# Overlapping the two batch halves: the next half's prologue moved into the tail of the current half on all five engines, with the first MLP layer split

A Trainium2 kernel in raw Bass, reviewed for correctness before it was run.

## The reference

~~~python
import numpy as np
import jax
import jax.numpy as jnp
def _softmax(x, axis=-1):
    return jax.nn.softmax(x, axis=axis)
def _gelu(x):
    return jax.nn.gelu(x, approximate=True)
def _silu(x):
    return jax.nn.silu(x)
def _sigmoid(x):
    return jax.nn.sigmoid(x)
def _layernorm(x, axis=-1, eps=1e-05):
    m = jnp.mean(x, axis=axis, keepdims=True)
    v = jnp.var(x, axis=axis, keepdims=True)
    return (x - m) / jnp.sqrt(v + eps)
def _scatter_add(tgt, idx, src, axis=0):
    return tgt.at[idx].add(src)
def _segment_sum(src, seg, n):
    return jax.ops.segment_sum(src, seg, n)
kernel_name = 'mk_dlrm_tower_d1_rec_r8_616f02'
def setup_inputs(seed: int=0):
    np.random.seed(seed)
    _w = jnp.asarray
    def _rec_inputs():
        import jax
        import jax.numpy as jnp
        _tk = jax.random.key(seed)
        dense_ctx = jax.random.normal(jax.random.fold_in(_tk, 190), (2048, 16), jnp.float32)
        ids = jnp.stack([jax.random.randint(jax.random.fold_in(_tk, 200 + f), (2048,), 0, v, jnp.int32) for f, v in enumerate([1250, 1000, 1250, 125000, 1250, 12500, 1000, 1000, 1250, 125000, 1250, 125000, 12500, 12500, 12500, 1250, 1000, 12500, 12500, 1000, 12500, 1250, 1000, 1250, 1000, 1000, 1000, 1250, 1250, 1000, 1000, 1000, 1000, 1250, 1250, 1250, 1250, 1250, 1000, 1250])], axis=1)
        tbl_0 = 0.05 * jax.random.normal(jax.random.fold_in(_tk, 500 + 0), (1250, 64), jnp.float32)
        tbl_1 = 0.05 * jax.random.normal(jax.random.fold_in(_tk, 500 + 1), (1000, 64), jnp.float32)
        tbl_2 = 0.05 * jax.random.normal(jax.random.fold_in(_tk, 500 + 2), (1250, 64), jnp.float32)
        tbl_3 = 0.05 * jax.random.normal(jax.random.fold_in(_tk, 500 + 3), (125000, 64), jnp.float32)
        tbl_4 = 0.05 * jax.random.normal(jax.random.fold_in(_tk, 500 + 4), (1250, 64), jnp.float32)
        tbl_5 = 0.05 * jax.random.normal(jax.random.fold_in(_tk, 500 + 5), (12500, 64), jnp.float32)
        tbl_6 = 0.05 * jax.random.normal(jax.random.fold_in(_tk, 500 + 6), (1000, 64), jnp.float32)
        tbl_7 = 0.05 * jax.random.normal(jax.random.fold_in(_tk, 500 + 7), (1000, 64), jnp.float32)
        tbl_8 = 0.05 * jax.random.normal(jax.random.fold_in(_tk, 500 + 8), (1250, 64), jnp.float32)
        tbl_9 = 0.05 * jax.random.normal(jax.random.fold_in(_tk, 500 + 9), (125000, 64), jnp.float32)
        tbl_10 = 0.05 * jax.random.normal(jax.random.fold_in(_tk, 500 + 10), (1250, 64), jnp.float32)
        tbl_11 = 0.05 * jax.random.normal(jax.random.fold_in(_tk, 500 + 11), (125000, 64), jnp.float32)
        tbl_12 = 0.05 * jax.random.normal(jax.random.fold_in(_tk, 500 + 12), (12500, 64), jnp.float32)
        tbl_13 = 0.05 * jax.random.normal(jax.random.fold_in(_tk, 500 + 13), (12500, 64), jnp.float32)
        tbl_14 = 0.05 * jax.random.normal(jax.random.fold_in(_tk, 500 + 14), (12500, 64), jnp.float32)
        tbl_15 = 0.05 * jax.random.normal(jax.random.fold_in(_tk, 500 + 15), (1250, 64), jnp.float32)
        tbl_16 = 0.05 * jax.random.normal(jax.random.fold_in(_tk, 500 + 16), (1000, 64), jnp.float32)
        tbl_17 = 0.05 * jax.random.normal(jax.random.fold_in(_tk, 500 + 17), (12500, 64), jnp.float32)
        tbl_18 = 0.05 * jax.random.normal(jax.random.fold_in(_tk, 500 + 18), (12500, 64), jnp.float32)
        tbl_19 = 0.05 * jax.random.normal(jax.random.fold_in(_tk, 500 + 19), (1000, 64), jnp.float32)
        tbl_20 = 0.05 * jax.random.normal(jax.random.fold_in(_tk, 500 + 20), (12500, 64), jnp.float32)
        tbl_21 = 0.05 * jax.random.normal(jax.random.fold_in(_tk, 500 + 21), (1250, 64), jnp.float32)
        tbl_22 = 0.05 * jax.random.normal(jax.random.fold_in(_tk, 500 + 22), (1000, 64), jnp.float32)
        tbl_23 = 0.05 * jax.random.normal(jax.random.fold_in(_tk, 500 + 23), (1250, 64), jnp.float32)
        tbl_24 = 0.05 * jax.random.normal(jax.random.fold_in(_tk, 500 + 24), (1000, 64), jnp.float32)
        tbl_25 = 0.05 * jax.random.normal(jax.random.fold_in(_tk, 500 + 25), (1000, 64), jnp.float32)
        tbl_26 = 0.05 * jax.random.normal(jax.random.fold_in(_tk, 500 + 26), (1000, 64), jnp.float32)
        tbl_27 = 0.05 * jax.random.normal(jax.random.fold_in(_tk, 500 + 27), (1250, 64), jnp.float32)
        tbl_28 = 0.05 * jax.random.normal(jax.random.fold_in(_tk, 500 + 28), (1250, 64), jnp.float32)
        tbl_29 = 0.05 * jax.random.normal(jax.random.fold_in(_tk, 500 + 29), (1000, 64), jnp.float32)
        tbl_30 = 0.05 * jax.random.normal(jax.random.fold_in(_tk, 500 + 30), (1000, 64), jnp.float32)
        tbl_31 = 0.05 * jax.random.normal(jax.random.fold_in(_tk, 500 + 31), (1000, 64), jnp.float32)
        tbl_32 = 0.05 * jax.random.normal(jax.random.fold_in(_tk, 500 + 32), (1000, 64), jnp.float32)
        tbl_33 = 0.05 * jax.random.normal(jax.random.fold_in(_tk, 500 + 33), (1250, 64), jnp.float32)
        tbl_34 = 0.05 * jax.random.normal(jax.random.fold_in(_tk, 500 + 34), (1250, 64), jnp.float32)
        tbl_35 = 0.05 * jax.random.normal(jax.random.fold_in(_tk, 500 + 35), (1250, 64), jnp.float32)
        tbl_36 = 0.05 * jax.random.normal(jax.random.fold_in(_tk, 500 + 36), (1250, 64), jnp.float32)
        tbl_37 = 0.05 * jax.random.normal(jax.random.fold_in(_tk, 500 + 37), (1250, 64), jnp.float32)
        tbl_38 = 0.05 * jax.random.normal(jax.random.fold_in(_tk, 500 + 38), (1000, 64), jnp.float32)
        tbl_39 = 0.05 * jax.random.normal(jax.random.fold_in(_tk, 500 + 39), (1250, 64), jnp.float32)
        _rk = jax.random.fold_in(_tk, 7)
        W_top1 = 0.0354441 * jax.random.normal(jax.random.fold_in(_tk, 801), (796, 512), jnp.float32)
        W_top2 = 0.0441942 * jax.random.normal(jax.random.fold_in(_tk, 802), (512, 256), jnp.float32)
        W_top3 = 0.0625 * jax.random.normal(jax.random.fold_in(_tk, 803), (256, 1), jnp.float32)
        b_top1 = jnp.zeros((512,), jnp.float32)
        b_top2 = jnp.zeros((256,), jnp.float32)
        return (dense_ctx, ids, tbl_0, tbl_1, tbl_2, tbl_3, tbl_4, tbl_5, tbl_6, tbl_7, tbl_8, tbl_9, tbl_10, tbl_11, tbl_12, tbl_13, tbl_14, tbl_15, tbl_16, tbl_17, tbl_18, tbl_19, tbl_20, tbl_21, tbl_22, tbl_23, tbl_24, tbl_25, tbl_26, tbl_27, tbl_28, tbl_29, tbl_30, tbl_31, tbl_32, tbl_33, tbl_34, tbl_35, tbl_36, tbl_37, tbl_38, tbl_39, W_top1, b_top1, W_top2, b_top2, W_top3)
    dense_ctx, ids, tbl_0, tbl_1, tbl_2, tbl_3, tbl_4, tbl_5, tbl_6, tbl_7, tbl_8, tbl_9, tbl_10, tbl_11, tbl_12, tbl_13, tbl_14, tbl_15, tbl_16, tbl_17, tbl_18, tbl_19, tbl_20, tbl_21, tbl_22, tbl_23, tbl_24, tbl_25, tbl_26, tbl_27, tbl_28, tbl_29, tbl_30, tbl_31, tbl_32, tbl_33, tbl_34, tbl_35, tbl_36, tbl_37, tbl_38, tbl_39, W_top1, b_top1, W_top2, b_top2, W_top3 = _rec_inputs()
    def _L0_rec_setup():
        import jax, jax.numpy as jnp
        import numpy as np
        B, N, E = (1024, 40, 64)
        P = N * (N - 1) // 2
        def _pair_indices(n):
            row, col = ([], [])
            for i in range(n - 1):
                for j in range(i + 1, n):
                    row.append(i)
                    col.append(j)
            return (np.asarray(row), np.asarray(col))
        key = jax.random.key(seed)
        k1, k2 = jax.random.split(key)
        inputs = jax.random.normal(k1, (B, N, E), dtype=jnp.float32)
        std = float(np.sqrt(2.0 / (E + E)))
        param = jax.random.normal(k2, (E, P, E), dtype=jnp.float32) * std
        return {'inputs': inputs, 'param': param}
    _L0_rec_all = _L0_rec_setup()
    _L0_rec_in = {k: v for k, v in _L0_rec_all.items() if k in ('param',)}
    del _L0_rec_all
    return {'dense_ctx': dense_ctx, 'ids': ids, 'tbl_0': tbl_0, 'tbl_1': tbl_1, 'tbl_2': tbl_2, 'tbl_3': tbl_3, 'tbl_4': tbl_4, 'tbl_5': tbl_5, 'tbl_6': tbl_6, 'tbl_7': tbl_7, 'tbl_8': tbl_8, 'tbl_9': tbl_9, 'tbl_10': tbl_10, 'tbl_11': tbl_11, 'tbl_12': tbl_12, 'tbl_13': tbl_13, 'tbl_14': tbl_14, 'tbl_15': tbl_15, 'tbl_16': tbl_16, 'tbl_17': tbl_17, 'tbl_18': tbl_18, 'tbl_19': tbl_19, 'tbl_20': tbl_20, 'tbl_21': tbl_21, 'tbl_22': tbl_22, 'tbl_23': tbl_23, 'tbl_24': tbl_24, 'tbl_25': tbl_25, 'tbl_26': tbl_26, 'tbl_27': tbl_27, 'tbl_28': tbl_28, 'tbl_29': tbl_29, 'tbl_30': tbl_30, 'tbl_31': tbl_31, 'tbl_32': tbl_32, 'tbl_33': tbl_33, 'tbl_34': tbl_34, 'tbl_35': tbl_35, 'tbl_36': tbl_36, 'tbl_37': tbl_37, 'tbl_38': tbl_38, 'tbl_39': tbl_39, 'W_top1': W_top1, 'b_top1': b_top1, 'W_top2': W_top2, 'b_top2': b_top2, 'W_top3': W_top3, 'L0_rec_param': _L0_rec_in['param']}
def reference(dense_ctx, ids, tbl_0, tbl_1, tbl_2, tbl_3, tbl_4, tbl_5, tbl_6, tbl_7, tbl_8, tbl_9, tbl_10, tbl_11, tbl_12, tbl_13, tbl_14, tbl_15, tbl_16, tbl_17, tbl_18, tbl_19, tbl_20, tbl_21, tbl_22, tbl_23, tbl_24, tbl_25, tbl_26, tbl_27, tbl_28, tbl_29, tbl_30, tbl_31, tbl_32, tbl_33, tbl_34, tbl_35, tbl_36, tbl_37, tbl_38, tbl_39, W_top1, b_top1, W_top2, b_top2, W_top3, L0_rec_param):
    import jax
    import jax.numpy as jnp
    def _L0_rec_ref(inputs, param):
        import jax, jax.numpy as jnp
        import numpy as np
        B, N, E = (1024, 40, 64)
        P = N * (N - 1) // 2
        def _pair_indices(n):
            row, col = ([], [])
            for i in range(n - 1):
                for j in range(i + 1, n):
                    row.append(i)
                    col.append(j)
            return (np.asarray(row), np.asarray(col))
        n = inputs.shape[1]
        rowidx, colidx = _pair_indices(n)
        p = inputs[:, rowidx]
        q = inputs[:, colidx]
        out = jnp.einsum('bie,fie,bif->bi', p, param, q)
        return out[:, None, :]
    e = jnp.stack([tbl_0[ids[:, 0]], tbl_1[ids[:, 1]], tbl_2[ids[:, 2]], tbl_3[ids[:, 3]], tbl_4[ids[:, 4]], tbl_5[ids[:, 5]], tbl_6[ids[:, 6]], tbl_7[ids[:, 7]], tbl_8[ids[:, 8]], tbl_9[ids[:, 9]], tbl_10[ids[:, 10]], tbl_11[ids[:, 11]], tbl_12[ids[:, 12]], tbl_13[ids[:, 13]], tbl_14[ids[:, 14]], tbl_15[ids[:, 15]], tbl_16[ids[:, 16]], tbl_17[ids[:, 17]], tbl_18[ids[:, 18]], tbl_19[ids[:, 19]], tbl_20[ids[:, 20]], tbl_21[ids[:, 21]], tbl_22[ids[:, 22]], tbl_23[ids[:, 23]], tbl_24[ids[:, 24]], tbl_25[ids[:, 25]], tbl_26[ids[:, 26]], tbl_27[ids[:, 27]], tbl_28[ids[:, 28]], tbl_29[ids[:, 29]], tbl_30[ids[:, 30]], tbl_31[ids[:, 31]], tbl_32[ids[:, 32]], tbl_33[ids[:, 33]], tbl_34[ids[:, 34]], tbl_35[ids[:, 35]], tbl_36[ids[:, 36]], tbl_37[ids[:, 37]], tbl_38[ids[:, 38]], tbl_39[ids[:, 39]]], axis=1)
    z = _L0_rec_ref(e, L0_rec_param)
    z = z.reshape(z.shape[0], -1)
    h = jnp.concatenate([z, dense_ctx], axis=1)
    h = jnp.maximum(h @ W_top1 + b_top1, 0.0)
    h = jnp.maximum(h @ W_top2 + b_top2, 0.0)
    y = h @ W_top3
    return y
_drawn_inputs = setup_inputs
def setup_inputs(seed=0):
    import zlib
    import numpy as np
    out = dict(_drawn_inputs(seed))
    spreads = {'b_top1': (0.0, 0.1), 'b_top2': (0.0, 0.1)}
    factors = {}
    for name, (base, spread) in spreads.items():
        noise = np.random.default_rng([zlib.crc32(name.encode()), seed]).standard_normal(out[name].shape)
        drawn = base * np.exp(spread * noise) if base else spread * noise
        out[name] = jnp.asarray(drawn.astype(out[name].dtype))
    for name, factor in factors.items():
        out[name] = (out[name] * factor).astype(out[name].dtype)
    return out
~~~

## The kernel before

This version passed the check below.

~~~python
from contextlib import ExitStack
import numpy as np
import concourse.bass as bass
from concourse import mybir
F32 = mybir.dt.float32
F32R = mybir.dt.float32r
I32 = mybir.dt.int32
ALU = mybir.AluOpType
ACT = mybir.ActivationFunctionType
P = 128
FIELDS = 40
E = 64
BATCH = 2048
HALVES = 2
HALF = BATCH // HALVES
BT = HALF // P
CH = 512
NCH = HALF // CH
DENSE = 16
H1, H2 = 512, 256
TILES = [(c, k) for c in range(FIELDS) for k in range((c + 1) // 2)]
PAIRS = FIELDS // 2
NT = len(TILES)
GROUP = 4
NG = NT // GROUP
SLOTS = 16
KT = -(-NT // (GROUP * SLOTS))
W_TILES = 4
NW = NT // W_TILES
NAT_SLOTS = 2
AHEAD = 8
GATHER_SEMS = NAT_SLOTS + AHEAD
U_SLOTS = 2
PROD_SLOTS = 8
Q_LEAD = 4
PAIR_LEAD = 2
RAW_SLOTS = 2
W_SLOTS = 4
WC = W_TILES * P // 2
Q_SLOTS = 3
DENSE_ROW = 104
LAST = KT - 1
DMA = 16
def pair_index(r, c):
    return r * (2 * FIELDS - 1 - r) // 2 + c - r - 1
def z_rows():
    rows = np.full((KT, P), -1)
    for i, (c, k) in enumerate(TILES):
        block, j = divmod(i, GROUP * SLOTS)
        slot, group = divmod(j, GROUP)
        for half in range(2):
            if 2 * k + half < c:
                rows[block, 32 * group + 2 * slot + half] = pair_index(2 * k + half, c)
    return rows
def build(nc, tables, ids, w_pairs, w1, b1, w2, b2, w3, dense_t, identity, shifted_ones, out):
    assert NT % GROUP == 0 and NT % W_TILES == 0 and NT % PROD_SLOTS == 0
    assert (FIELDS - 1) % Q_SLOTS == 0 and PAIRS == 2 * GATHER_SEMS and NW % W_SLOTS == 0 and NW % RAW_SLOTS == 0 and PROD_SLOTS == 2 * GROUP
    with ExitStack() as ctx:
        def sb(name, shape, dt=F32):
            return ctx.enter_context(nc.sbuf_tensor(name, shape, dt))
        def ps(name, shape):
            return ctx.enter_context(nc.psum_tensor(name, shape, F32))
        def sem(name):
            return ctx.enter_context(nc.semaphore(name))
        ids_sb = sb("ids_sb", [P, FIELDS * BT], I32)
        nat = sb("nat", [P, NAT_SLOTS, BT, 2, E])
        emb_t = sb("emb_t", [P, FIELDS // 2, HALF])
        q_parts = sb("q_parts", [P, Q_SLOTS, 2, HALF], F32R)
        w_raw = sb("w_raw", [P, RAW_SLOTS, WC])
        w_hi = sb("w_hi", [P, RAW_SLOTS, WC], F32R)
        w_lo = sb("w_lo", [P, RAW_SLOTS, WC], F32R)
        w_parts = sb("w_parts", [P, W_SLOTS, W_TILES * P], F32R)
        prod = sb("prod", [P, PROD_SLOTS, HALF])
        z_t = sb("z_t", [P, KT, HALF])
        w1_sb = sb("w1_sb", [P, KT, H1])
        w2_sb = sb("w2_sb", [P, H1 // P, H2])
        w3_sb = sb("w3_sb", [P, H2 // P])
        b1_sb = sb("b1_sb", [P, H1 // P])
        b2_sb = sb("b2_sb", [P, H2 // P])
        ident = sb("ident", [P, P])
        ones = sb("ones", [P, 62])
        h1 = [prod[:, 2 * n:2 * n + 2, :].rearrange("p a (m x) -> p (a m) x", x=CH) for n in range(NCH)]
        y_rows = [prod[0:1, 3 * NCH + n, 0:CH] for n in range(NCH)]
        h2 = [prod[:, 2 * NCH + n, :].rearrange("p (m x) -> p m x", x=CH) for n in range(NCH)]
        u = ps("u", [P, U_SLOTS, NCH, CH])
        e_ps = ps("e_ps", [P, HALF])
        z_ps = ps("z_ps", [P, NCH, CH])
        u_banks = u[:, :, :, :].rearrange("p s n x -> p (s n) x")
        consts_loaded = sem("consts_loaded")
        ids_loaded = sem("ids_loaded")
        mlp_weights_loaded = sem("mlp_weights_loaded")
        dense_loaded = sem("dense_loaded")
        gathered = [sem(f"gathered_{s}") for s in range(GATHER_SEMS)]
        w_raw_loaded = [sem(f"w_raw_loaded_{s}") for s in range(RAW_SLOTS)]
        slot_taken = sem("slot_taken")
        transposed = sem("transposed")
        emb_ready = sem("emb_ready")
        q_hi_ready = sem("q_hi_ready")
        q_lo_ready = sem("q_lo_ready")
        q_loaded = [sem(f"q_loaded_{s}") for s in range(Q_SLOTS)]
        w_hi_placed = sem("w_hi_placed")
        w_lo_ready = sem("w_lo_ready")
        w_lo_placed = [sem(f"w_lo_placed_{s}") for s in range(W_SLOTS)]
        u_ready = sem("u_ready")
        prod_ready = sem("prod_ready")
        summed = sem("summed")
        z_copied = sem("z_copied")
        pad_set = sem("pad_set")
        h1_ready = sem("h1_ready")
        h1_relu = sem("h1_relu")
        h2_ready = sem("h2_ready")
        h2_relu = sem("h2_relu")
        y_ready = sem("y_ready")
        y_copied = sem("y_copied")
        y_stored = sem("y_stored")
        block = ctx.enter_context(nc.Block())
        def first_tile(c):
            return sum((cc + 1) // 2 for cc in range(c))
        def gathered_rows(p):
            if NAT_SLOTS <= p < GATHER_SEMS:
                return emb_t[:, p + PAIRS - GATHER_SEMS, :].rearrange("p (t a e) -> p t a e", a=2, e=E)
            return nat[:, p % NAT_SLOTS, :, :, :]
        def split_step(c):
            return 4 if c >= 16 else 2 if c >= 8 else 1
        def split_at(c, n):
            step = split_step(c)
            first = first_tile(c) - Q_LEAD - (NCH - 1) * step
            return max(first - first % step, first_tile(c - 2)) + n * step
        def pair_at(p):
            return max(split_at(2 * p, 0) - PAIR_LEAD, 0)
        pairs_at = {i: [p for p in range(2, PAIRS) if pair_at(p) == i] for i in range(NT)}
        fields_at = {i: [(c, n) for c in range(4, FIELDS) for n in range(NCH) if split_at(c, n) == i]
                     for i in range(NT)}
        def own(c):
            return slice((c % 2) * E, (c % 2) * E + E)
        def q_loads(half, c):
            return half * ((FIELDS - 1) // Q_SLOTS) + (c - 1) // Q_SLOTS + 1
        @block.sync
        def _(sp):
            sp.dma_start(ident[:], identity).then_inc(consts_loaded, DMA)
            sp.dma_start(ones[:], shifted_ones).then_inc(consts_loaded, DMA)
            def load_w(half, lap, j):
                sp.wait_ge(w_lo_ready, lap * NW + max(j - RAW_SLOTS + 1, 0))
                sp.dma_start(w_raw[:, j % RAW_SLOTS, :], w_pairs[j]).then_inc(w_raw_loaded[j % RAW_SLOTS], DMA)
            def place_w_lo(half, lap, j):
                sp.wait_ge(w_lo_ready, lap * NW + j + 1)
                for part in range(2):
                    sp.dma_start(w_parts[E:P, j % W_SLOTS, part * WC:part * WC + WC].bitcast(F32),
                                 w_lo[part * E:part * E + E, j % RAW_SLOTS, :].bitcast(F32)
                                 ).then_inc(w_lo_placed[j % W_SLOTS], DMA)
            def load_q(half, lap, c):
                sp.wait_ge(q_lo_ready, lap * (FIELDS - 1) + c)
                sp.dma_start(q_parts[own(c + 1), c % Q_SLOTS, :, :].bitcast(F32),
                             q_parts[own(c), c % Q_SLOTS, :, :].bitcast(F32)).then_inc(q_loaded[c % Q_SLOTS], DMA)
            with sp.Fori(0, HALVES) as half:
                lap = half + 1
                for j in range(RAW_SLOTS):
                    load_w(half, lap, j)
                for j in range(RAW_SLOTS):
                    place_w_lo(half, lap, j)
                    load_w(half, lap, j + RAW_SLOTS)
                    if j == 0:
                        load_q(half, lap, 1)
                load_q(half, lap, 2)
                load_q(half, lap, 3)
                for i in range(NT):
                    j, at = divmod(i, W_TILES)
                    if at == 2 and j + RAW_SLOTS < NW:
                        place_w_lo(half, lap, j + RAW_SLOTS)
                    if at == 2 and j + 2 * RAW_SLOTS < NW:
                        load_w(half, lap, j + 2 * RAW_SLOTS)
                    for c, n in fields_at[i]:
                        if n == NCH - 1:
                            load_q(half, lap, c)
        @block.gpsimd
        def _(pool):
            with pool.Fori(0, HALVES) as half:
                lap = half + 1
                pool.wait_ge(transposed, lap * PAIRS)
                pool.dma_start(ids_sb[:], ids[bass.ds(half, 1)].rearrange("a p n -> (a p) n")
                               ).then_inc(ids_loaded, DMA)
                pool.wait_ge(ids_loaded, half * DMA + DMA)
                for p in range(PAIRS):
                    if p == NAT_SLOTS:
                        pool.wait_ge(prod_ready, lap * NT)
                    elif p >= GATHER_SEMS:
                        before = p - NAT_SLOTS if p >= GATHER_SEMS + NAT_SLOTS else p - GATHER_SEMS
                        pool.wait_ge(transposed, lap * PAIRS + before + 1)
                    pool.sem_inc(slot_taken, 1)
                    rows = gathered_rows(p)
                    for c in (2 * p, 2 * p + 1):
                        for t in range(BT):
                            col = c * BT + t
                            nc.gpsimd.indirect_dma_start(
                                out=rows[:, t, c % 2, :], out_offset=None, in_=tables[c],
                                in_offset=bass.IndirectOffsetOnAxis(ap=ids_sb[:, col:col + 1], axis=0),
                            ).then_inc(gathered[p % GATHER_SEMS], DMA)
        @block.scalar
        def _(act):
            act.sem_inc(emb_ready, PAIRS)
            act.sem_inc(q_hi_ready, FIELDS - 1)
            act.sem_inc(w_hi_placed, NW)
            act.sem_inc(z_copied, KT)
            act.sem_inc(h1_relu, NCH * H1 // P)
            act.sem_inc(h2_relu, NCH * H2 // P)
            act.sem_inc(y_copied, NCH)
            act.sem_inc(y_stored, NCH * DMA)
            act.wait_ge(ids_loaded, DMA)
            act.dma_start(w1_sb[:], w1).then_inc(mlp_weights_loaded, DMA)
            act.dma_start(w2_sb[:], w2).then_inc(mlp_weights_loaded, DMA)
            act.dma_start(w3_sb[:], w3).then_inc(mlp_weights_loaded, DMA)
            act.dma_start(b1_sb[:], b1).then_inc(mlp_weights_loaded, DMA)
            act.dma_start(b2_sb[:], b2).then_inc(mlp_weights_loaded, DMA)
            act.wait_ge(pad_set, 1)
            act.wait_ge(mlp_weights_loaded, 5 * DMA)
            def copy_pair(half, lap, p):
                act.wait_ge(transposed, lap * PAIRS + p + 1)
                if p == 0:
                    act.wait_ge(prod_ready, lap * NT)
                nc.scalar.activation(emb_t[:, p, :], e_ps[:], ACT.Copy).then_inc(emb_ready, 1)
            def hi_of_field(half, lap, c):
                act.wait_ge(emb_ready, lap * PAIRS + c // 2 + 1)
                act.wait_ge(u_ready, lap * NT + (first_tile(c - Q_SLOTS + 1) if c > Q_SLOTS else 0))
                nc.scalar.activation(q_parts[own(c), c % Q_SLOTS, 0, :], emb_t[own(c), c // 2, :], ACT.Copy
                                     ).then_inc(q_hi_ready, 1)
            def split_w(half, lap, j):
                raw = w_raw[:, j % RAW_SLOTS, :]
                act.wait_ge(w_raw_loaded[j % RAW_SLOTS], (half * (NW // RAW_SLOTS) + j // RAW_SLOTS + 1) * DMA)
                nc.scalar.activation(w_hi[:, j % RAW_SLOTS, :], raw, ACT.Copy)
                act.wait_ge(u_ready, lap * NT + max(j - W_SLOTS + 1, 0) * W_TILES)
                for part in range(2):
                    ins = nc.scalar.activation(w_parts[0:E, j % W_SLOTS, part * WC:part * WC + WC],
                                               raw[part * E:part * E + E, :], ACT.Copy)
                ins.then_inc(w_hi_placed, 1)
            def copy_z(half, lap, block_of_z):
                act.wait_ge(summed, lap * NG + min((block_of_z + 1) * SLOTS, NG))
                if block_of_z == 0:
                    act.wait_ge(h1_ready, lap * (NCH * H1 // P))
                rows = slice(0, DENSE_ROW if block_of_z == LAST else P)
                nc.scalar.activation(z_t[rows, block_of_z, :], z_ps[rows, :, :], ACT.Copy
                                     ).then_inc(z_copied, 1)
            with act.Fori(0, HALVES) as half:
                lap = half + 1
                split_w(half, lap, 0)
                copy_pair(half, lap, 0)
                hi_of_field(half, lap, 1)
                split_w(half, lap, 1)
                copy_pair(half, lap, 1)
                hi_of_field(half, lap, 2)
                hi_of_field(half, lap, 3)
                act.dma_start(z_t[DENSE_ROW:DENSE_ROW + DENSE, LAST, :],
                              dense_t[:, bass.ds(half * HALF, HALF)]).then_inc(dense_loaded, DMA)
                for i in range(NT):
                    if i % W_TILES == 0 and i // W_TILES + RAW_SLOTS < NW:
                        split_w(half, lap, i // W_TILES + RAW_SLOTS)
                    for p in pairs_at[i]:
                        copy_pair(half, lap, p)
                    for c, n in fields_at[i]:
                        if n == 0:
                            hi_of_field(half, lap, c)
                    g, at = divmod(i, GROUP)
                    if at == 3 and g >= 1 and g % SLOTS == 0:
                        copy_z(half, lap, g // SLOTS - 1)
                copy_z(half, lap, LAST)
                for n in range(NCH):
                    for m in range(H1 // P):
                        act.wait_ge(h1_ready, lap * (NCH * H1 // P) + n * (H1 // P) + m + 1)
                        nc.scalar.activation(h1[n][:, m, :], u_banks[:, m, :], ACT.Relu, bias=b1_sb[:, m:m + 1]
                                             ).then_inc(h1_relu, 1)
                    for m in range(H2 // P):
                        act.wait_ge(h2_ready, lap * (NCH * H2 // P) + n * (H2 // P) + m + 1)
                        nc.scalar.activation(h2[n][:, m, :], e_ps[:, m * CH:m * CH + CH], ACT.Relu,
                                             bias=b2_sb[:, m:m + 1]).then_inc(h2_relu, 1)
                    act.wait_ge(y_ready, lap * NCH + n + 1)
                    nc.scalar.activation(y_rows[n], z_ps[0:1, n, :], ACT.Copy).then_inc(y_copied, 1)
                    act.wait_ge(y_copied, lap * NCH + n + 1)
                    act.dma_start(out[:, bass.ds(half * HALF + n * CH, CH)], y_rows[n]).then_inc(y_stored, DMA)
            act.wait_ge(y_stored, (HALVES + 1) * NCH * DMA)
        @block.vector
        def _(dve):
            dve.sem_inc(q_lo_ready, FIELDS - 1)
            dve.sem_inc(w_lo_ready, NW)
            dve.sem_inc(prod_ready, NT)
            nc.vector.memset(z_t[96:P, LAST, :], 0.0).then_inc(pad_set, 1)
            def lo_of_field(half, lap, c, n):
                if n == 0:
                    dve.wait_ge(q_hi_ready, lap * (FIELDS - 1) + c)
                cols = slice(n * CH, n * CH + CH)
                ins = nc.vector.tensor_tensor(q_parts[own(c), c % Q_SLOTS, 1, cols], emb_t[own(c), c // 2, cols],
                                              q_parts[own(c), c % Q_SLOTS, 0, cols].bitcast(F32), ALU.subtract)
                if n == NCH - 1:
                    ins.then_inc(q_lo_ready, 1)
            def lo_of_w(half, lap, j):
                dve.wait_ge(w_hi_placed, lap * NW + j + 1)
                if j >= RAW_SLOTS:
                    i = j - RAW_SLOTS
                    dve.wait_ge(w_lo_placed[i % W_SLOTS], (half * (NW // W_SLOTS) + i // W_SLOTS + 1) * 2 * DMA)
                nc.vector.tensor_tensor(w_lo[:, j % RAW_SLOTS, :], w_raw[:, j % RAW_SLOTS, :],
                                        w_hi[:, j % RAW_SLOTS, :].bitcast(F32), ALU.subtract
                                        ).then_inc(w_lo_ready, 1)
            with dve.Fori(0, HALVES) as half:
                lap = half + 1
                for c in (1, 2, 3):
                    if c <= RAW_SLOTS:
                        lo_of_w(half, lap, c - 1)
                    for n in range(NCH):
                        lo_of_field(half, lap, c, n)
                for i, (c, k) in enumerate(TILES):
                    for split, n in fields_at[i]:
                        lo_of_field(half, lap, split, n)
                    if k == 0:
                        dve.wait_ge(emb_ready, lap * PAIRS + c // 2 + 1)
                    if i == 3 * NCH:
                        dve.wait_ge(y_stored, lap * NCH * DMA)
                    if i % GROUP == 0:
                        dve.wait_ge(summed, lap * NG + max(i // GROUP - 1, 0))
                    dve.wait_ge(u_ready, lap * NT + i + 1)
                    nc.vector.tensor_tensor(prod[:, i % PROD_SLOTS, :],
                                            u[:, i % U_SLOTS, :, :].rearrange("p n x -> p (n x)"),
                                            emb_t[:, k, :], ALU.mult).then_inc(prod_ready, 1)
                    if i % W_TILES == 1 and i // W_TILES + RAW_SLOTS < NW:
                        lo_of_w(half, lap, i // W_TILES + RAW_SLOTS)
        @block.tensor
        def _(pe):
            pe.sem_inc(transposed, PAIRS)
            pe.sem_inc(u_ready, NT)
            pe.sem_inc(summed, NG)
            pe.sem_inc(h1_ready, NCH * H1 // P)
            pe.sem_inc(h2_ready, NCH * H2 // P)
            pe.sem_inc(y_ready, NCH)
            pe.wait_ge(consts_loaded, 2 * DMA)
            def transpose_pair(half, lap, p):
                pe.wait_ge(gathered[p % GATHER_SEMS], (half * 2 + p // GATHER_SEMS + 1) * (2 * BT * DMA))
                pe.wait_ge(emb_ready, lap * PAIRS + p)
                if p == 0:
                    pe.wait_ge(h2_relu, lap * (NCH * H2 // P))
                for t in range(BT):
                    mm = nc.tensor.transpose(e_ps[:, t * P:t * P + P],
                                             gathered_rows(p)[:, t, :, :].rearrange("p a e -> p (a e)"), ident[:])
                mm.then_inc(transposed, 1)
            def contract(half, lap, i):
                c, k = TILES[i]
                j, at = divmod(i, W_TILES)
                if at == 0:
                    pe.wait_ge(w_hi_placed, lap * NW + j + 1)
                    pe.wait_ge(w_lo_placed[j % W_SLOTS], (half * (NW // W_SLOTS) + j // W_SLOTS + 1) * 2 * DMA)
                if k == 0:
                    pe.wait_ge(q_loaded[c % Q_SLOTS], q_loads(half, c) * DMA)
                pe.wait_ge(prod_ready, lap * NT + max(i - U_SLOTS + 1, 0))
                w = w_parts[:, j % W_SLOTS, at * P:at * P + P]
                for n in range(NCH):
                    cols = slice(n * CH, n * CH + CH)
                    nc.tensor.matmul(u[:, i % U_SLOTS, n, :], w, q_parts[:, c % Q_SLOTS, 0, cols],
                                     start=True, stop=False)
                    mm = nc.tensor.matmul(u[:, i % U_SLOTS, n, :], w, q_parts[:, c % Q_SLOTS, 1, cols],
                                          start=False, stop=True)
                mm.then_inc(u_ready, 1)
            def sum_group(half, lap, g, n):
                block_of_z, slot = divmod(g, SLOTS)
                if n == 0:
                    pe.wait_ge(prod_ready, lap * NT + GROUP * (g + 1))
                if n == 0 and slot == 0:
                    pe.wait_ge(z_copied, lap * KT + block_of_z)
                    if block_of_z == 0:
                        pe.wait_ge(y_copied, lap * NCH)
                last = slot == SLOTS - 1 or g == NG - 1
                for a in range(GROUP):
                    mm = nc.tensor.matmul(z_ps[32 * a:32 * a + 32, n, :], ones[:, 30 - 2 * slot:62 - 2 * slot],
                                          prod[:, (GROUP * g + a) % PROD_SLOTS, n * CH:n * CH + CH],
                                          start=(slot == 0), stop=last)
                if n == NCH - 1:
                    mm.then_inc(summed, 1)
            def mlp(half, lap):
                pe.wait_ge(mlp_weights_loaded, 5 * DMA)
                pe.wait_ge(z_copied, lap * KT + KT)
                pe.wait_ge(dense_loaded, half * DMA + DMA)
                pe.wait_ge(prod_ready, lap * NT + NT)
                pe.wait_ge(emb_ready, lap * PAIRS + PAIRS)
                for n in range(NCH):
                    cols = slice(n * CH, n * CH + CH)
                    for m in range(H1 // P):
                        if n >= 1:
                            pe.wait_ge(h1_relu, lap * (NCH * H1 // P) + (n - 1) * (H1 // P) + m + 1)
                        for j in range(KT):
                            mm = nc.tensor.matmul(u_banks[:, m, :], w1_sb[:, j, m * P:m * P + P],
                                                  z_t[:, j, cols], start=(j == 0), stop=(j == KT - 1))
                        mm.then_inc(h1_ready, 1)
                    for m in range(H2 // P):
                        if n >= 1:
                            pe.wait_ge(h2_relu, lap * (NCH * H2 // P) + (n - 1) * (H2 // P) + m + 1)
                        for j in range(H1 // P):
                            if m == 0:
                                pe.wait_ge(h1_relu, lap * (NCH * H1 // P) + n * (H1 // P) + j + 1)
                            mm = nc.tensor.matmul(e_ps[:, m * CH:m * CH + CH], w2_sb[:, j, m * P:m * P + P],
                                                  h1[n][:, j, :], start=(j == 0), stop=(j == H1 // P - 1))
                        mm.then_inc(h2_ready, 1)
                    for j in range(H2 // P):
                        pe.wait_ge(h2_relu, lap * (NCH * H2 // P) + n * (H2 // P) + j + 1)
                        mm = nc.tensor.matmul(z_ps[0:1, n, :], w3_sb[:, j:j + 1], h2[n][:, j, :],
                                              start=(j == 0), stop=(j == H2 // P - 1))
                    mm.then_inc(y_ready, 1)
            with pe.Fori(0, HALVES) as half:
                lap = half + 1
                transpose_pair(half, lap, 0)
                transpose_pair(half, lap, 1)
                for i in range(NT):
                    for p in pairs_at[i]:
                        transpose_pair(half, lap, p)
                    contract(half, lap, i)
                    g, at = divmod(i, GROUP)
                    if at % 2 == 1 and g >= 1:
                        sum_group(half, lap, g - 1, at // 2)
                for n in range(NCH):
                    sum_group(half, lap, NG - 1, n)
                mlp(half, lap)
def kernel(**inputs):
    import concourse.bacc as bacc
    from concourse.bass_utils import run_bass_kernel_spmd
    a = {k: np.ascontiguousarray(v) for k, v in inputs.items()}
    param = np.concatenate([a["L0_rec_param"], np.zeros((E, 1, E), np.float32)], axis=1)
    order = [pair_index(2 * k + h, c) if 2 * k + h < c else -1 for c, k in TILES for h in range(2)]
    w_pairs = param[:, order, :].reshape(E, NW, 2, WC).transpose(1, 2, 0, 3).reshape(NW, P, WC)
    rows = z_rows()
    w1_ext = np.concatenate([a["W_top1"], np.zeros((1, H1), np.float32)], axis=0)
    rows[LAST, DENSE_ROW:DENSE_ROW + DENSE] = FIELDS * (FIELDS - 1) // 2 + np.arange(DENSE)
    w1 = w1_ext[rows].transpose(1, 0, 2)
    shifted_ones = np.zeros((P, 62), np.float32)
    shifted_ones[:E, 30] = shifted_ones[E:, 31] = 1.0
    arrays = {f"tbl_{c}": a[f"tbl_{c}"] for c in range(FIELDS)}
    arrays |= {
        "ids": a["ids"].reshape(HALVES, BT, P, FIELDS).transpose(0, 2, 3, 1).reshape(HALVES, P, FIELDS * BT),
        "w_pairs": w_pairs,
        "w1": w1,
        "b1": a["b_top1"].reshape(H1 // P, P).T,
        "w2": a["W_top2"].reshape(H1 // P, P, H2).transpose(1, 0, 2),
        "b2": a["b_top2"].reshape(H2 // P, P).T,
        "w3": a["W_top3"].reshape(H2 // P, P).T,
        "dense_t": a["dense_ctx"].T,
        "identity": np.eye(P, dtype=np.float32),
        "shifted_ones": shifted_ones,
    }
    nc = bacc.Bacc("TRN2", target_bir_lowering=False, num_devices=1)
    feeds, aps = {}, {}
    for name, array in arrays.items():
        array = np.ascontiguousarray(array)
        feeds[f"in_{name}"] = array
        aps[name] = nc.dram_tensor(f"in_{name}", array.shape, mybir.dt.from_np(array.dtype),
                                   kind="ExternalInput").ap()
    out = nc.dram_tensor("y", (1, BATCH), F32, kind="ExternalOutput").ap()
    tables = [aps.pop(f"tbl_{c}") for c in range(FIELDS)]
    build(nc, tables, out=out, **aps)
    r = run_bass_kernel_spmd(nc, [feeds], core_ids=[0])
    return r.results[0]["y"].reshape(BATCH, 1)
~~~

## The change

The kernel handles 2048 rows as two halves, and each half used to begin with a serial prologue of id load, first gathers, two transposes, and weight and field splits. The change moves that prologue into a `start` helper on SP, Pool, ACT and DVE, called once before the loop and again late in each trip for the next half, so it overlaps the last group sum and the MLP. The tensor engine's `finish` weaves the next half's first two transposes in with first-layer matmuls that do not yet need the last z block. A third, all-zero id row feeds the prologue that follows the last half.

~~~diff
--- before.py
+++ after.py
@@ -151,19 +151,21 @@
             def load_q(half, lap, c):
                 sp.wait_ge(q_lo_ready, lap * (FIELDS - 1) + c)
                 sp.dma_start(q_parts[own(c + 1), c % Q_SLOTS, :, :].bitcast(F32),
                              q_parts[own(c), c % Q_SLOTS, :, :].bitcast(F32)).then_inc(q_loaded[c % Q_SLOTS], DMA)
+            def start(half, lap):
+                for j in range(RAW_SLOTS):
+                    load_w(half, lap, j)
+                load_q(half, lap, 1)
+                place_w_lo(half, lap, 0)
+                load_w(half, lap, RAW_SLOTS)
+                load_q(half, lap, 2)
+                place_w_lo(half, lap, 1)
+                load_w(half, lap, RAW_SLOTS + 1)
+                load_q(half, lap, 3)
+            start(0, 1)
             with sp.Fori(0, HALVES) as half:
                 lap = half + 1
-                for j in range(RAW_SLOTS):
-                    load_w(half, lap, j)
-                for j in range(RAW_SLOTS):
-                    place_w_lo(half, lap, j)
-                    load_w(half, lap, j + RAW_SLOTS)
-                    if j == 0:
-                        load_q(half, lap, 1)
-                load_q(half, lap, 2)
-                load_q(half, lap, 3)
                 for i in range(NT):
                     j, at = divmod(i, W_TILES)
                     if at == 2 and j + RAW_SLOTS < NW:
                         place_w_lo(half, lap, j + RAW_SLOTS)
@@ -171,31 +173,38 @@
                         load_w(half, lap, j + 2 * RAW_SLOTS)
                     for c, n in fields_at[i]:
                         if n == NCH - 1:
                             load_q(half, lap, c)
+                start(half + 1, lap + 1)
         @block.gpsimd
         def _(pool):
-            with pool.Fori(0, HALVES) as half:
-                lap = half + 1
+            def gather_pair(p):
+                pool.sem_inc(slot_taken, 1)
+                rows = gathered_rows(p)
+                for c in (2 * p, 2 * p + 1):
+                    for t in range(BT):
+                        col = c * BT + t
+                        nc.gpsimd.indirect_dma_start(
+                            out=rows[:, t, c % 2, :], out_offset=None, in_=tables[c],
+                            in_offset=bass.IndirectOffsetOnAxis(ap=ids_sb[:, col:col + 1], axis=0),
+                        ).then_inc(gathered[p % GATHER_SEMS], DMA)
+            def start(half, lap):
                 pool.wait_ge(transposed, lap * PAIRS)
                 pool.dma_start(ids_sb[:], ids[bass.ds(half, 1)].rearrange("a p n -> (a p) n")
                                ).then_inc(ids_loaded, DMA)
                 pool.wait_ge(ids_loaded, half * DMA + DMA)
-                for p in range(PAIRS):
-                    if p == NAT_SLOTS:
-                        pool.wait_ge(prod_ready, lap * NT)
-                    elif p >= GATHER_SEMS:
+                for p in range(NAT_SLOTS):
+                    gather_pair(p)
+            start(0, 1)
+            with pool.Fori(0, HALVES) as half:
+                lap = half + 1
+                pool.wait_ge(prod_ready, lap * NT)
+                for p in range(NAT_SLOTS, PAIRS):
+                    if p >= GATHER_SEMS:
                         before = p - NAT_SLOTS if p >= GATHER_SEMS + NAT_SLOTS else p - GATHER_SEMS
                         pool.wait_ge(transposed, lap * PAIRS + before + 1)
-                    pool.sem_inc(slot_taken, 1)
-                    rows = gathered_rows(p)
-                    for c in (2 * p, 2 * p + 1):
-                        for t in range(BT):
-                            col = c * BT + t
-                            nc.gpsimd.indirect_dma_start(
-                                out=rows[:, t, c % 2, :], out_offset=None, in_=tables[c],
-                                in_offset=bass.IndirectOffsetOnAxis(ap=ids_sb[:, col:col + 1], axis=0),
-                            ).then_inc(gathered[p % GATHER_SEMS], DMA)
+                    gather_pair(p)
+                start(half + 1, lap + 1)
         @block.scalar
         def _(act):
             act.sem_inc(emb_ready, PAIRS)
             act.sem_inc(q_hi_ready, FIELDS - 1)
@@ -238,17 +247,19 @@
                     act.wait_ge(h1_ready, lap * (NCH * H1 // P))
                 rows = slice(0, DENSE_ROW if block_of_z == LAST else P)
                 nc.scalar.activation(z_t[rows, block_of_z, :], z_ps[rows, :, :], ACT.Copy
                                      ).then_inc(z_copied, 1)
+            def start(half, lap):
+                copy_pair(half, lap, 1)
+                hi_of_field(half, lap, 1)
+                split_w(half, lap, 0)
+                hi_of_field(half, lap, 2)
+                split_w(half, lap, 1)
+                hi_of_field(half, lap, 3)
+            copy_pair(0, 1, 0)
+            start(0, 1)
             with act.Fori(0, HALVES) as half:
                 lap = half + 1
-                split_w(half, lap, 0)
-                copy_pair(half, lap, 0)
-                hi_of_field(half, lap, 1)
-                split_w(half, lap, 1)
-                copy_pair(half, lap, 1)
-                hi_of_field(half, lap, 2)
-                hi_of_field(half, lap, 3)
                 act.dma_start(z_t[DENSE_ROW:DENSE_ROW + DENSE, LAST, :],
                               dense_t[:, bass.ds(half * HALF, HALF)]).then_inc(dense_loaded, DMA)
                 for i in range(NT):
                     if i % W_TILES == 0 and i // W_TILES + RAW_SLOTS < NW:
@@ -260,9 +271,11 @@
                             hi_of_field(half, lap, c)
                     g, at = divmod(i, GROUP)
                     if at == 3 and g >= 1 and g % SLOTS == 0:
                         copy_z(half, lap, g // SLOTS - 1)
+                copy_pair(half + 1, lap + 1, 0)
                 copy_z(half, lap, LAST)
+                start(half + 1, lap + 1)
                 for n in range(NCH):
                     for m in range(H1 // P):
                         act.wait_ge(h1_ready, lap * (NCH * H1 // P) + n * (H1 // P) + m + 1)
                         nc.scalar.activation(h1[n][:, m, :], u_banks[:, m, :], ACT.Relu, bias=b1_sb[:, m:m + 1]
@@ -297,15 +310,17 @@
                     dve.wait_ge(w_lo_placed[i % W_SLOTS], (half * (NW // W_SLOTS) + i // W_SLOTS + 1) * 2 * DMA)
                 nc.vector.tensor_tensor(w_lo[:, j % RAW_SLOTS, :], w_raw[:, j % RAW_SLOTS, :],
                                         w_hi[:, j % RAW_SLOTS, :].bitcast(F32), ALU.subtract
                                         ).then_inc(w_lo_ready, 1)
+            def start(half, lap):
+                for c in (1, 2, 3):
+                    for n in range(NCH):
+                        lo_of_field(half, lap, c, n)
+                    if c <= RAW_SLOTS:
+                        lo_of_w(half, lap, c - 1)
+            start(0, 1)
             with dve.Fori(0, HALVES) as half:
                 lap = half + 1
-                for c in (1, 2, 3):
-                    if c <= RAW_SLOTS:
-                        lo_of_w(half, lap, c - 1)
-                    for n in range(NCH):
-                        lo_of_field(half, lap, c, n)
                 for i, (c, k) in enumerate(TILES):
                     for split, n in fields_at[i]:
                         lo_of_field(half, lap, split, n)
                     if k == 0:
@@ -319,8 +334,9 @@
                                             u[:, i % U_SLOTS, :, :].rearrange("p n x -> p (n x)"),
                                             emb_t[:, k, :], ALU.mult).then_inc(prod_ready, 1)
                     if i % W_TILES == 1 and i // W_TILES + RAW_SLOTS < NW:
                         lo_of_w(half, lap, i // W_TILES + RAW_SLOTS)
+                start(half + 1, lap + 1)
         @block.tensor
         def _(pe):
             pe.sem_inc(transposed, PAIRS)
             pe.sem_inc(u_ready, NT)
@@ -331,9 +347,9 @@
             pe.wait_ge(consts_loaded, 2 * DMA)
             def transpose_pair(half, lap, p):
                 pe.wait_ge(gathered[p % GATHER_SEMS], (half * 2 + p // GATHER_SEMS + 1) * (2 * BT * DMA))
                 pe.wait_ge(emb_ready, lap * PAIRS + p)
-                if p == 0:
+                if p == 2:
                     pe.wait_ge(h2_relu, lap * (NCH * H2 // P))
                 for t in range(BT):
                     mm = nc.tensor.transpose(e_ps[:, t * P:t * P + P],
                                              gathered_rows(p)[:, t, :, :].rearrange("p a e -> p (a e)"), ident[:])
@@ -369,23 +385,34 @@
                                           prod[:, (GROUP * g + a) % PROD_SLOTS, n * CH:n * CH + CH],
                                           start=(slot == 0), stop=last)
                 if n == NCH - 1:
                     mm.then_inc(summed, 1)
-            def mlp(half, lap):
+            def first_layer(half, lap, n, m, blocks):
+                for j in blocks:
+                    if n == 0 and m == 0 and j == LAST:
+                        pe.wait_ge(z_copied, lap * KT + KT)
+                        pe.wait_ge(dense_loaded, half * DMA + DMA)
+                    mm = nc.tensor.matmul(u_banks[:, m, :], w1_sb[:, j, m * P:m * P + P],
+                                          z_t[:, j, n * CH:n * CH + CH], start=(j == 0), stop=(j == LAST))
+                if LAST in blocks:
+                    mm.then_inc(h1_ready, 1)
+            def finish(half, lap):
+                transpose_pair(half + 1, lap + 1, 0)
                 pe.wait_ge(mlp_weights_loaded, 5 * DMA)
-                pe.wait_ge(z_copied, lap * KT + KT)
-                pe.wait_ge(dense_loaded, half * DMA + DMA)
-                pe.wait_ge(prod_ready, lap * NT + NT)
-                pe.wait_ge(emb_ready, lap * PAIRS + PAIRS)
+                pe.wait_ge(z_copied, lap * KT + LAST)
+                pe.wait_ge(prod_ready, lap * NT + NT - 1)
+                first_layer(half, lap, 0, 0, range(LAST))
                 for n in range(NCH):
-                    cols = slice(n * CH, n * CH + CH)
+                    sum_group(half, lap, NG - 1, n)
+                first_layer(half, lap, 0, 1, range(LAST))
+                transpose_pair(half + 1, lap + 1, 1)
+                for n in range(NCH):
                     for m in range(H1 // P):
                         if n >= 1:
                             pe.wait_ge(h1_relu, lap * (NCH * H1 // P) + (n - 1) * (H1 // P) + m + 1)
-                        for j in range(KT):
-                            mm = nc.tensor.matmul(u_banks[:, m, :], w1_sb[:, j, m * P:m * P + P],
-                                                  z_t[:, j, cols], start=(j == 0), stop=(j == KT - 1))
-                        mm.then_inc(h1_ready, 1)
+                        first_layer(half, lap, n, m, range(LAST if n == 0 and m < 2 else 0, KT))
+                    if n == 0:
+                        pe.wait_ge(emb_ready, (lap + 1) * PAIRS + NAT_SLOTS)
                     for m in range(H2 // P):
                         if n >= 1:
                             pe.wait_ge(h2_relu, lap * (NCH * H2 // P) + (n - 1) * (H2 // P) + m + 1)
                         for j in range(H1 // P):
@@ -398,22 +425,20 @@
                         pe.wait_ge(h2_relu, lap * (NCH * H2 // P) + n * (H2 // P) + j + 1)
                         mm = nc.tensor.matmul(z_ps[0:1, n, :], w3_sb[:, j:j + 1], h2[n][:, j, :],
                                               start=(j == 0), stop=(j == H2 // P - 1))
                     mm.then_inc(y_ready, 1)
+            for p in range(NAT_SLOTS):
+                transpose_pair(0, 1, p)
             with pe.Fori(0, HALVES) as half:
                 lap = half + 1
-                transpose_pair(half, lap, 0)
-                transpose_pair(half, lap, 1)
                 for i in range(NT):
                     for p in pairs_at[i]:
                         transpose_pair(half, lap, p)
                     contract(half, lap, i)
                     g, at = divmod(i, GROUP)
                     if at % 2 == 1 and g >= 1:
                         sum_group(half, lap, g - 1, at // 2)
-                for n in range(NCH):
-                    sum_group(half, lap, NG - 1, n)
-                mlp(half, lap)
+                finish(half, lap)
 def kernel(**inputs):
     import concourse.bacc as bacc
     from concourse.bass_utils import run_bass_kernel_spmd
     a = {k: np.ascontiguousarray(v) for k, v in inputs.items()}
@@ -425,11 +450,12 @@
     rows[LAST, DENSE_ROW:DENSE_ROW + DENSE] = FIELDS * (FIELDS - 1) // 2 + np.arange(DENSE)
     w1 = w1_ext[rows].transpose(1, 0, 2)
     shifted_ones = np.zeros((P, 62), np.float32)
     shifted_ones[:E, 30] = shifted_ones[E:, 31] = 1.0
+    ids = a["ids"].reshape(HALVES, BT, P, FIELDS).transpose(0, 2, 3, 1).reshape(HALVES, P, FIELDS * BT)
     arrays = {f"tbl_{c}": a[f"tbl_{c}"] for c in range(FIELDS)}
     arrays |= {
-        "ids": a["ids"].reshape(HALVES, BT, P, FIELDS).transpose(0, 2, 3, 1).reshape(HALVES, P, FIELDS * BT),
+        "ids": np.concatenate([ids, np.zeros_like(ids[:1])], axis=0),
         "w_pairs": w_pairs,
         "w1": w1,
         "b1": a["b_top1"].reshape(H1 // P, P).T,
         "w2": a["W_top2"].reshape(H1 // P, P, H2).transpose(1, 0, 2),
~~~

## The check

The check is the build for the chip, then a run in the instruction-level simulator with its race detector on. The run must end, and the outputs must be finite and agree with the reference within bounds. The ways it can end:

A. it passes
B. a data race: two accesses to the same memory (SBUF, PSUM or DRAM) that nothing orders, a PSUM bank conflict among them
C. a semaphore race: a wait that different increments can meet, or an increment or clear that is not ordered with a wait and can change what the wait sees
D. deadlock or hang: instructions wait on each other for ever, whether the build finds the cycle, the simulator stops, or the run times out
E. NaN or inf turns up in an output or on the way
F. wrong values: finite, but they differ from the reference by more than the check allows
G. a read of memory that was never written or still holds another tile's data, or an access out of bounds
H. the build refuses the kernel: no space, an operand or instruction that the hardware rules do not allow, or a check of the builder such as low-precision accumulation
I. the chip stops the program with an error

## The review, before the run

Constants: NT=400, NG=100, KT=7, LAST=6, NW=100, PAIRS=20. Every semaphore whose waits count in `lap` is pre-incremented by one lap.

**`e_ps` (least trust).** The wait on `h2_relu` moved from `p == 0` to `p == 2`.
- Pair 0 of the next half waits for `emb_ready >= (lap+1)*20`, so this half's pair 19 has been copied out. The previous half's h2 was closed at this half's pair 2.
- Pair 1 waits for one more copy.
- The h2 matmuls wait on `pe.wait_ge(emb_ready, (lap + 1) * PAIRS + NAT_SLOTS)`, so both early pairs are out first.
- Pair 2 sits at tile 0 of the next half and waits for `h2_relu >= lap*4`. Closed.

**`u` banks.** `first_layer(half, lap, 0, 0, range(LAST))` writes bank 0 after `prod_ready >= lap*NT + NT - 1`.
- That covers tile 398, the last user of slot 0. Tile 399 is in slot 1, banks 2 and 3.
- Bank 1, and later banks 2 and 3, are written after `sum_group(NG-1)` has waited for all 400 products.
- The open groups in banks 0 and 1 resume at j=6 with `start` false. Only `z_ps`, `e_ps` and other `u` banks are written in between, so the written-bits survive.
- The next half's `contract(0)` follows the n=1 h2 matmuls, which waited for every `h1_relu`.

**`z_t`, `z_ps`.**
- Blocks 0–5 are covered by `z_copied >= lap*7+6`. Block 6 and the dense rows are waited for at the first j == LAST.
- `copy_z(LAST)` writes block 6 while PE reads blocks 0–5, so the ranges are disjoint.
- The next dense DMA follows ACT's waits on every `h1_ready`.
- The y matmuls follow the block 6 copy.

**`emb_t`, `nat`, `ids_sb`.**
- `copy_pair(half + 1, lap + 1, 0)` waits for `prod_ready >= (lap+1)*NT`, so no product still reads pairs 0 or 1.
- The Pool `start` waits for all 20 transposes before reloading ids and reusing `nat`.
- Staging into `emb_t` 12–19 still waits on `prod_ready` at the top of the loop.

**`q_parts`, `w_*`.**
- In `start`, `hi_of_field` and `split_w` wait for `u_ready >= (lap+1)*400`. All contracts are then done, and with them every earlier `q_loaded` and `w_lo_placed` wait.
- `load_w` 0 and 1 wait for `w_lo_ready >= (lap+1)*100`, which frees `w_raw` and `w_hi`.
- `lo_of_w` 0 and 1 have no direct `w_lo_placed` wait. They get it through `w_hi_placed`, then `u_ready`, then PE's wait.

**`prod` aliases.** `h1_ready` comes after the last `sum_group` in PE order. The next products wait on `u_ready` from contracts issued after the y matmuls. The y rows in slots 6 and 7 are held by the `y_stored` wait at i=6.

**Counts.**
- `q_loaded`: 13 per slot per half, so field 1 of half 1 waits for the 14th, issued by `start`.
- `w_raw_loaded`: 50 per slot per half.
- `gathered[0]`: the third prologue waits for 5*256, which is two per half plus one.
- `ids_loaded`: 16, 32, 48.

No wait can be met early by a later increment; each later round on a DMA semaphore follows a wait on the earlier round.

**Deadlock.**
- PE needs the next gathers, which depend only on this half's transposes.
- PE's pair 1 needs ACT's copy of pair 0, which needs all products. DVE finishes those without help from `finish`, since tile 396 needs only groups 0–97 summed.
- ACT's `copy_z(LAST)` needs group 99, which PE sums before pair 1.
- ACT, DVE and SP issue the fields and weight blocks of `start` in compatible orders, and none of these waits on the MLP.

**Extra prologue.** `half + 1` reaches 2 and `ids` now has three rows. Zero ids gather valid rows, so there is no NaN. Its results feed no output. A few of its SP DMAs (`load_w` 2 and 3, `place_w_lo`, `load_q`) are never waited for at the end. They touch only private SBUF, and nothing reuses that memory. This is the one residual unknown.

Numerics are unchanged: the accumulation order per bank is the same.

Chances: A 87%, B 4%, C 3%, D 2%, E 0.5%, F 1%, G 1%, H 1%, I 0.5%.
Forecast: A.

## The result

The version failed with a semaphore race.

~~~text
SemaphoreRace: The program ends on core 0 but no engine of the core is ordered after these semaphore increments. Wait for each on core 0 before the program ends (a plain Pool drain also waits for Pool's own DMAs):
  semaphore $114 w_raw_loaded_0: SP (I-931) (incremented it to 1632)
  semaphore $115 w_raw_loaded_1: SP (I-942) (incremented it to 1632)
  semaphore $121 q_loaded_0: SP (I-946) (incremented it to 432)
  semaphore $122 q_loaded_1: SP (I-924) (incremented it to 432)
  semaphore $123 q_loaded_2: SP (I-935) (incremented it to 432)
  semaphore $126 w_lo_placed_0: SP (I-928) (incremented it to 1616), SP (I-929) (incremented it to 1632)
  semaphore $127 w_lo_placed_1: SP (I-939) (incremented it to 1616), SP (I-940) (incremented it to 1632)
~~~

## The repair

A later version passed the same check. Against the failing version:

~~~diff
--- before.py
+++ after.py
@@ -175,6 +175,11 @@
                         if n == NCH - 1:
                             load_q(half, lap, c)
                 start(half + 1, lap + 1)
+            for slot in range(RAW_SLOTS):
+                sp.wait_ge(w_raw_loaded[slot], (HALVES * (NW // RAW_SLOTS) + 2) * DMA)
+                sp.wait_ge(w_lo_placed[slot], (HALVES * (NW // W_SLOTS) + 1) * 2 * DMA)
+            for c in (1, 2, 3):
+                sp.wait_ge(q_loaded[c % Q_SLOTS], q_loads(HALVES, c) * DMA)
         @block.gpsimd
         def _(pool):
             def gather_pair(p):
~~~

## Why

**The cause.** The loop has two trips, and SP now ends each with `start(half + 1, lap + 1)`. After trip `half` = 0 this prepares the second half, and that half's own waits consume the transfers. After trip `half` = 1 it prepares a third half that never runs. Some of its DMAs raise semaphores that no engine waits for at the new count.

The arithmetic, with NW = 100 and 16 per DMA:

- **`w_raw_loaded`.** A half loads each of the two slots 50 times, so two halves give 100 loads, or 1600. The third prologue loads each slot twice more: weight blocks 0 and 1, then `load_w(half, lap, RAW_SLOTS)` and `load_w(half, lap, RAW_SLOTS + 1)`. That makes 102 × 16 = 1632. ACT's last waits are `split_w(half, lap, 0)` and `split_w(half, lap, 1)` with `half` = 2, which wait for (100 + 0 + 1) × 16 = 1616. The step to 1632 has no waiter.
- **`w_lo_placed`.** Each of four slots takes 25 placements per half with two DMAs each, so 1600 after two halves. The prologue places weight blocks 0 and 1, which takes slots 0 and 1 to 1616 and then 1632. The highest waits, in `contract` and `lo_of_w`, stop at 1600. Both increments per slot are therefore listed, and slots 2 and 3 are not.
- **`q_loaded`.** Each slot takes 13 loads per half, 26 in two halves. Fields 1, 2 and 3 add one each, so 27 × 16 = 432. PE's last wait is 26 × 16 = 416, because no `contract` follows.

These are exactly the seven semaphores and counts in the message. The instruction numbers, in ascending order, also follow `start`: `q_loaded_1`, two for `w_lo_placed_0`, `w_raw_loaded_0`, `q_loaded_2`, two for `w_lo_placed_1`, `w_raw_loaded_1`, `q_loaded_0`. That is the order of its calls after the first two loads.

The other prologue DMAs are absent because they do have waiters. Pool waits on `ids_loaded`. PE's `transpose_pair` for pairs 0 and 1 waits on `gathered`. ACT waits for the first load of each raw slot. In the version before the change every SP transfer in the loop had a consumer in the same half, so nothing was left over.

**The repair.** SP waits after its loop:

- `sp.wait_ge(w_raw_loaded[slot], (HALVES * (NW // RAW_SLOTS) + 2) * DMA)` is 1632.
- `sp.wait_ge(w_lo_placed[slot], (HALVES * (NW // W_SLOTS) + 1) * 2 * DMA)` is 1632 for slots 0 and 1.
- `sp.wait_ge(q_loaded[c % Q_SLOTS], q_loads(HALVES, c) * DMA)` is 432.

All the added lines belong to the fix, and there are no others. This orders SP after each transfer has landed, so it removes the race and does not merely hide it. The needless third prologue still runs. Leaving it out after the last trip would remove these increments at their source (not run).

**Not settled.** The repaired version passed the whole check, so nothing else in the change fails it. The message does not explain why increments such as `slot_taken`, which nothing waits for in either version, are not listed.

## On a chip

The code shows no harm to `y`, because the unfinished transfers write only bytes of `w_raw`, `w_parts` and `q_parts` that nothing reads afterwards. The Trainium skill, page "DMA: Bandwidth & Descriptors", says a DMA semaphore must be 0 at its first DMA use, so an increment that lands after the program ends could disturb a later user of that semaphore. Whether the end of a program on the chip waits for such DMAs is not shown.

## The review in hindsight

The review found the cause and then dismissed it. It wrote that "A few of its SP DMAs (`load_w` 2 and 3, `place_w_lo`, `load_q`) are never waited for at the end. They touch only private SBUF, and nothing reuses that memory." It called this "the one residual unknown", gave C 3% and forecast A.

The step that went wrong was judging the leftover DMAs by the memory they write. The semaphore increment of each is an event of its own, and the message asks for a wait on each before the program ends. The review's check under Counts, "No wait can be met early by a later increment", does not look at increments left over when the program ends.

Setting the last increment beside the last wait would have shown it: 1632 against 1616 for `w_raw_loaded`, 1632 against 1600 for `w_lo_placed` slots 0 and 1, 432 against 416 for `q_loaded`. ACT's closing line `act.wait_ge(y_stored, (HALVES + 1) * NCH * DMA)` stands outside the loop and waits for the final stores, while SP had no such line.

The least trust was put on `e_ps`. The repaired version passed with those lines unchanged.

## What to carry to other kernels

When the next trip's prologue is moved to the end of a loop body and every trip runs it, the last trip issues work that no later trip consumes. For each DMA semaphore, compute the final count and the highest value any engine waits for. If the count is larger, add a wait before the program ends or leave the surplus DMAs out, even when the data is never used; for Pool's own DMAs a plain Pool drain also serves, as the message says. A DMA that nobody waits for is a finding in itself, separate from whether its bytes matter.
